# A change to a kernel

A Trainium2 kernel in raw Bass. Each change is traced through the code before it is run; then its result is given, and at the end why.

## The inputs

The reference program's inputs, by name, type and shape:

~~~text
x: float32 [4, 256, 256]
fside_BxS2xS2_0: float32 [4, 256, 256]
ctx_1024: float32 [4, 256, 128]
L0_attn_w_kv_a: float32 [256, 320]
L0_attn_q_a_gamma: float32 [192]
L0_attn_w_qb: float32 [192, 3072]
L0_attn_kv_a_gamma: float32 [64]
L0_attn_w_kvb: float32 [64, 4096]
L0_attn_w_o: float32 [2048, 256]
L0_ffn_router_w: float32 [32, 256]
L0_ffn_e_bias: float32 [32]
L0_ffn_W_gate: float32 [32, 256, 128]
L0_ffn_W_up: float32 [32, 256, 128]
L0_ffn_W_down: float32 [32, 128, 256]
L0_ffn_shared_gate: float32 [256, 256]
L0_ffn_shared_up: float32 [256, 256]
L0_ffn_shared_down: float32 [256, 256]
~~~

## The kernel

This version passes the check below. Parts that the changes do not touch are left out, as marked.

~~~python
from contextlib import ExitStack
import concourse.bass as bass
from concourse import mybir
ALU = mybir.AluOpType
ACT = mybir.ActivationFunctionType
AX = mybir.AxisListType
F32 = mybir.dt.float32
BF16 = mybir.dt.bfloat16
U32 = mybir.dt.uint32
P = 128
B, S, D = 4, 256, 256
NT = B * S // P
NJ = S // P
KD = D // P
NH, DN, DR, DV, QL, KL = 16, 128, 64, 128, 192, 64
DQK = KL + DR
HC = 4
GH = 4
NHU = B * NH
E, TOPK, NG, TKG = 32, 4, 8, 3
EG = E // NG
CAP = 40
SLOTS = E * CAP
NS = SLOTS // P
XG = 4
NG_E = E // XG
XR = 64
I = 128
WE = 2 * KD * I + D
SM_SCALE = 1.0 / float(DN + DR) ** 0.5
EPS_LN, EPS_RMS, EPS_Q, QMAX = 1e-5, 1e-6, 1e-6, 127.0
ROUND = 12582912.0
NOSLOT = 4096.0
BANK_S, BANK_PT, BANK_O, BANK_Q, BANK_W = 0, 2, 3, 4, 5
NBANK = 8
NW = NBANK - BANK_W
C_ID, C_MASK, C_TRI, C_COS, C_SIN, C_I32, C_I8, C_SLOT0 = 0, 128, 256, 384, 512, 640, 672, 680
NCONST = 712
SLOTS_A, SLOTS_B, SLOTS_C = 9, 10, 5
NHOME = SLOTS_A + SLOTS_B + SLOTS_C
CROSS_AND_ROUTE = (
    ("x_stats", 0), ("x_norm", 2), ("x_T", 4), ("x_smooth", 2), ("x_scale", 1), ("x_back", 4), ("x_qscale", 1),
    ("x_round", 2), ("x_qT", 4), ("x_mm", 3), ("x_tanh", 1), ("x_gate", 1), ("x_smooth2", 2), ("x_scale2", 1),
    ("x_back2", 4), ("x_qscale2", 1), ("x_round2", 2), ("x_qT2", 4), ("x_mm2", 3), ("r_stats", 0), ("r_norm", 2),
    ("r_T", 4), ("r_logit", 3), ("r_groups", 1), ("r_best", 1), ("r_choose", 1), ("r_weights", 1), ("r_pos", 4),
    ("r_slots", 1)) + tuple((f"scatter{i}", 4) for i in range(NJ * TOPK))
def plan():
    places = [[] for _ in range(4 * NHU + 200)]
    steps = [("setup",), ("ln1_stats", 0), ("ln1_norm", 0), ("hT", 0), ("hT", 1), ("fused", 0), ("fused", 1),
             ("prepT", 0), ("latents", 0), ("prepT", 1), ("latents", 1), ("latT", 0), ("prepM", 0),
             ("prepT", 2), ("latT", 1), ("prepT", 3), ("prepT", 4), ("prepM", 1), ("prepT", 5), ("prepT", 6),
             ("prepM", 2), ("prepT", 7), ("ln1_stats", 1), ("ln1_norm", 1), ("prepM", 3)]
    for p, at in ((4, 0), (5, 3), (6, 9), (7, 13)):
        places[at].append(("prepT", 2 * p))
        places[at + 1].append(("prepT", 2 * p + 1))
        places[at + 3].append(("prepM", p))
    for b, at in ((1, 6), (2, 36), (3, 50)):
        if b > 1:
            places[at - 4].append(("ln1_stats", b))
            places[at - 2].append(("ln1_norm", b))
        for t in (2 * b, 2 * b + 1):
            for kind, gap in (("hT", 0), ("fused", 2), ("latents", 5), ("latT", 8)):
                places[at + gap].append((kind, t))
            at += 5
    units = [(NJ * b + j, c) for b in range(B) for c in range(NH // HC) for j in range(NJ)]
    ahead = 3
    for u in units[:ahead]:
        steps += [("q",) + u, ("rope",) + u, ("qT",) + u]
    for b in range(B):
        at = 4 * (NH * (b + 1) + 3) + 2 if b < B - 1 else 4 * NHU
        places[at].append(("y", 2 * b))
        places[at + 2].append(("y_add", 2 * b))
        places[at + 4].append(("y", 2 * b + 1))
        places[at + 5].append(("y_add", 2 * b + 1))
        at += 2
        at += 4
        for kind, gap in CROSS_AND_ROUTE:
            at += gap if b < B - 1 else min(gap, 2)
            places[at].append(("scatter", b, int(kind[-1])) if kind[:-1] == "scatter" else (kind, b))
        places[4 * (NH * b + (15 if b else 2)) + 3].append(("wx", b))
    places[4 * 5 + 1].append(("rwT",))
    for i in range(3):
        places[4 * (6 + i) + 1].append(("shT", i))
    steps += [("attention",)]
    for hn in range(NHU):
        steps.append(("scores", hn))
        steps += places[4 * hn]
        if hn >= 2:
            steps.append(("probsT", hn - 2))
        steps += places[4 * hn + 1]
        u = hn // 2 + ahead
        if u < len(units) and hn % 2 == 0:
            steps.append(("q",) + units[u])
        steps += places[4 * hn + 2]
        if u < len(units) and hn % 2 == 0:
            steps.append(("rope",) + units[u])
        if hn >= 4 and hn % 2 == 0:
            steps.append(("pv", hn // 2 - 2))
        steps += places[4 * hn + 3]
        if u < len(units) and hn % 2 == 1:
            steps.append(("qT",) + units[u])
    steps += [("probsT", NHU - 2), ("pv", NHU // 2 - 2), ("probsT", NHU - 1), ("pv", NHU // 2 - 1), ("tail",)]
    fill = [(f"s{i}", bb) for bb in range(B - 1) for i in range(2)]
    at = 0
    for i, place in enumerate(places[4 * NHU:]):
        steps += place
        at += 1
        if i > 20 and i % 7 == 0 and fill:
            steps.append(fill.pop(0))
    assert not fill
    steps += [("s0", B - 1), ("s1", B - 1)]
    steps += [("xpT", i) for i in range(NS // 2)]
    for g in range(NG_E + 2):
        if g < NG_E:
            steps.append(("gate_up", g))
        if 0 < g <= NG_E:
            steps.append(("hidT", g - 1))
        if g > 1:
            steps.append(("down", g - 2))
    for t in range(NT):
        steps.append(("combine", t))
    return steps
ITEMS = {
    "hT": [("hT", 1)], "fused": [("fused", 1)], "latT": [("latT", 1)],
    "prepT": [("prepT", 1)], "prepM": [("prepM", 1)],
    "q": [("q", 1)], "qT": [("qT", 1)], "y": [("y", 1)],
    "wx": [("fsT", 1), ("cxT", 1)], "rwT": [("rwT", 1)], "shT": [("shT", 1)],
    "x_T": [("xT", 1)], "x_back": [("xs", 1), ("ws", 1)], "x_qT": [("xqT", 1), ("xb", 1)],
    "x_mm": [("h1", 1)], "x_back2": [("as", 1)], "x_qT2": [("aqT", 1), ("wb", 1)], "x_mm2": [("h2", 1)],
    "r_T": [("h3T", 1)], "r_logit": [("logit", 1)], "r_pos": [("pos", 1)],
    "s0": [("sg", 1), ("su", 1)], "s1": [("sd", 1)],
    "xpT": [("xpT", 1)], "gate_up": [("gu", 1)], "hidT": [("hidT", 1)], "down": [("dn", 1)],
}
class Ring:
    def __init__(self, steps):
        self.at = {}
        filled, emptied, n = [0] * NBANK, [0] * NBANK, 0
        ring = list(range(NBANK))
        self.before_attention = None
        for step in steps:
            if step[0] == "attention":
                self.before_attention = list(emptied)
                ring = list(range(BANK_W, NBANK))
            elif step[0] == "tail":
                ring = list(range(NBANK))
            for name, empties in ITEMS.get(step[0], []):
                if name in ("q", "qT"):
                    k = BANK_Q
                else:
                    k = ring[n % len(ring)]
                    n += 1
                self.at[(name,) + step[1:]] = (k, emptied[k], filled[k] + 1, emptied[k] + empties)
                filled[k] += 1
                emptied[k] += empties
def decoder_layer(nc, x, fside, ctx_w, w_kv_a, q_gamma, w_qb, kv_gamma, w_kvb, w_o, router_w, e_bias,
                  w_gate, w_up, w_down, sh_gate, sh_up, sh_down, consts, out):
    steps = plan()
    ring = Ring(steps)
    xp_dram = nc.dram_tensor("expert_rows", (SLOTS, D), F32, kind="Internal").ap()
    y_dram = nc.dram_tensor("expert_out", (E * XR, D), F32, kind="Internal").ap()
    with ExitStack() as stack:
        def sb(name, shape, dt=F32):
            return stack.enter_context(nc.sbuf_tensor(name, shape, dt))
        def sem(name):
            return stack.enter_context(nc.semaphore(name))
        psum = stack.enter_context(nc.psum_tensor("psum", [P, NBANK, 512], F32))
        ps_pt = psum[:, BANK_PT, :]
# ... lines 168 to 179 left out
        w_mo = sb("w_folded_out", [P, NH // 2, D])
# ... lines 181 to 183 left out
        shT = sb("shared_wT", [P, 3, KD, D])
# ... lines 185 to 192 left out
        qT = reg_b[:, 4096:6144].rearrange("p (c h t) -> p c h t", c=2, h=HC)
        wf0 = reg_c[:, 0:2048].rearrange("p (h m) -> p h m", h=NH)
        wf1 = reg_c[0:64, 2048:4096].rearrange("p (h m) -> p h m", h=NH)
        oT = reg_g[:, :].rearrange("p (b i t) -> p b i t", b=2, i=NH // 2)
        xpT = reg_g[:, 0:KD * (SLOTS + XR - CAP)].rearrange("p (k s) -> p k s", k=KD)
# ... lines 198 to 203 left out
        def home(e):
            s = e % NHOME
            if s < SLOTS_A:
                r, o = reg_a, s * WE
            elif s < SLOTS_A + SLOTS_B:
                r, o = reg_b, (s - SLOTS_A) * WE
            else:
                r, o = reg_c, (s - SLOTS_A - SLOTS_B) * WE
            return r[:, o:o + WE]
        def gate_up_of(e):
            return home(e)[:, 0:2 * KD * I].rearrange("p (k m) -> p k m", k=KD)
        def down_of(e):
            return home(e)[:, 2 * KD * I:WE]
# ... lines 217 to 220 left out
        probsT = reg_t[:, 1152:2688].rearrange("p (u q) -> p u q", u=4)
# ... lines 222 to 260 left out
        h3T = sb("h_moeT", [P, B, KD, S])
# ... lines 262 to 290 left out
        sg = {n: sem(n) for n in names}
# ... lines 292 to 295 left out
        def c_(o, n):
            return cst[:, o:o + n]
        ident = c_(C_ID, P)
        def bank(item):
            return psum[:, ring.at[item][0], :]
        def wait_empty(eng, item):
            k, before, _, _ = ring.at[item]
            if before:
                eng.wait_ge(bank_emptied[k], before)
        def wait_filled(eng, item):
            k, _, filled, _ = ring.at[item]
            eng.wait_ge(bank_filled[k], filled)
        def wait_emptied(eng, item):
            k, _, _, after = ring.at[item]
            eng.wait_ge(bank_emptied[k], after)
        def fills(ins, item):
            ins.then_inc(bank_filled[ring.at[item][0]], 1)
        def empties(ins, item):
            ins.then_inc(bank_emptied[ring.at[item][0]], 1)
        step_no = {}
        for step in steps:
# ... lines 317 to 319 left out
        def nth(*step):
            return step_no[step][1]
        q_order = [step for step in steps if step[0] == "qT"]
        @block.sync
        def _(sp):
            def load_expert(e):
                s = ld_experts[e // XG]
                w = gate_up_of(e)
                sp.dma_start(w[:, :, 0:I], w_gate[e].rearrange("(k p) i -> p k i", p=P)).then_inc(s, 16)
                sp.dma_start(w[:, :, I:], w_up[e].rearrange("(k p) i -> p k i", p=P)).then_inc(s, 16)
                sp.dma_start(down_of(e), w_down[e]).then_inc(s, 16)
# ... lines 331 to 368 left out
            for e in range(SLOTS_A + SLOTS_B, NHOME):
                load_expert(e)
            sp.wait_ge(sg["scores_ready"], NHU)
            for e in range(SLOTS_A + 5, SLOTS_A + 8):
                load_expert(e)
            for b in range(B):
                sp.wait_ge(scattered[b], 16 * NJ * TOPK)
            for i in range(NS // 2):
                sp.dma_start(rows[:, 2 * i:2 * i + 2, :],
# ... lines 378 to 380 left out
            def store_outputs(i):
                wait_emptied(sp, ("dn", i))
                sp.dma_start(yv[:, 2 * i:2 * i + 2, :], ybuf[:, i % 3, :].rearrange("p (i d) -> p i d", i=2)
                             ).then_inc(y_stored[i], 16)
            for e in range(NHOME, E):
                if (e - NHOME) % XG == 0:
                    wait_filled(sp, ("dn", (e - NHOME) // XG))
                load_expert(e)
                if (e - NHOME) % XG == XG - 1:
# ... lines 390 to 398 left out
        def _(pe):
            def mm(out_, lhsT, rhs, first=True, last=True):
                return nc.tensor.matmul(out_, lhsT, rhs, start=first, stop=last)
            def mm_halves(out_, lhsT, rhs, first=True, last=True):
                h = P // 2
                mm(out_[0:h], lhsT[:, 0:h], rhs, first, last)
                return mm(out_[h:P], lhsT[:, h:P], rhs, first, last)
            def turn(out_, in_, idn=None):
                return nc.tensor.transpose(out_, in_, ident if idn is None else idn)
            def bf(item):
                return bank(item).bitcast(BF16)
            for step in steps:
# ... lines 411 to 437 left out
                elif kind == "prepT":
                    h, = a
                    if h % (NH // 2) == 0:
                        pe.wait_ge(ld_fold[h // (NH // 2)], 16 * 4)
                    wait_empty(pe, step)
                    turn(bank(step)[:, 0:P], wq0[:, h, :])
# ... lines 444 to 480 left out
                elif kind == "scores":
# ... lines 482 to 486 left out
                    if n % HC == 0:
                        for j in range(NJ):
                            wait_emptied(pe, ("qT", NJ * b + j, n // HC))
                    if hn >= 2:
                        pe.wait_ge(sg["exp_done"], hn - 1)
                    o = psum[:, BANK_S + hn % 2, :]
                    q = qT[:, (hn // HC) % 2, n % HC, :]
                    mm(o[:, 0:P], id_bf[:], mask_bf[:], True, False)
                    mm(o[0:64, 0:64], q[:, 0:64], kT[:, b, 0:64], False, True)
                    mm(o[64:P, 0:P], q[:, 64:P], kT[:, b, 0:P], False, True)
                    mm(o[:, P:3 * P], q[:, P:2 * P], kT[:, b, :], True, False)
                    mm(o[:, 2 * P:3 * P], id_bf[:], mask_bf[:], False, True).then_inc(sg["scores_ready"], 1)
                elif kind == "probsT":
                    hn, = a
                    pe.wait_ge(sg["probs_normed"], hn + 1)
                    if hn >= 1:
                        pe.wait_ge(sg["probsT_copied"], hn)
                    for i in range(3):
                        last = turn(ps_pt[:, i * P:(i + 1) * P], probs[:, hn % 3, i * P:(i + 1) * P])
                    last.then_inc(sg["probsT_done"], 1)
                elif kind == "pv":
                    pr, = a
                    b = pr // (NH // 2)
                    pe.wait_ge(sg["probsT_copied"], 2 * pr + 2)
                    if pr % 2 == 0 and pr:
                        pe.wait_ge(sg["heads_copied"], pr // 2)
                    c0 = (pr % 2) * S
                    for i in range(2):
                        mm(ps_o[i * KL:(i + 1) * KL, c0:c0 + S], kv[:, 2 * b, 0:KL],
                           probsT[:, (2 * pr + i) % 4, 0:2 * P], True, False)
                    for i in range(2):
                        last = mm(ps_o[i * KL:(i + 1) * KL, c0 + P:c0 + S], kv[:, 2 * b + 1, 0:KL],
                                  probsT[:, (2 * pr + i) % 4, 2 * P:3 * P], False, True)
                    last.then_inc(sg["heads_done"], 1)
                elif kind == "tail":
                    pe.wait_ge(sg["exp_done"], NHU)
                    pe.wait_ge(sg["probsT_copied"], NHU)
                    pe.wait_ge(sg["heads_copied"], NHU // GH)
                elif kind == "y":
                    t, = a
                    pe.wait_ge(sg["heads_copied"], (NH // GH) * (t // NJ + 1))
                    wait_empty(pe, step)
                    for i in range(NH // 2):
                        last = mm(bank(step)[:, 0:D], oT[:, (t // NJ) % 2, i, (t % 2) * P:(t % 2 + 1) * P], w_mo[:, i, :], i == 0, i == NH // 2 - 1)
                    fills(last, step)
                elif kind == "wx":
                    b, = a
                    item = ("fsT", b)
                    if b == 0:
                        pe.wait_ge(ld["fs"], 16)
                        pe.wait_ge(ld["cx"], 16)
                    wait_empty(pe, item)
                    for k in range(KD):
                        for o in range(2):
                            last = turn(bank(item)[:, k * 256 + o * P:k * 256 + (o + 1) * P],
                                        fs[:, b, o, k * P:(k + 1) * P])
                    fills(last, item)
# ... lines 544 to 548 left out
                elif kind == "rwT":
# ... lines 550 to 553 left out
                    fills(last, step)
                elif kind == "shT":
                    i, = a
                    if i == 0:
# ... lines 558 to 649 left out
                elif kind == "r_T":
                    b, = a
                    item = ("h3T", b)
                    pe.wait_ge(sg["h_ready"], nth("r_stats", b) + 1)
                    wait_empty(pe, item)
# ... lines 655 to 658 left out
                    fills(last, item)
                elif kind == "r_logit":
                    b, = a
                    item = ("logit", b)
                    wait_emptied(pe, ("rwT",))
                    wait_emptied(pe, ("h3T", b))
                    wait_empty(pe, item)
                    for j in range(NJ):
                        for k in range(KD):
                            last = mm_halves(bank(item)[:, j * E:(j + 1) * E], h3T[:, b, k, j * P:(j + 1) * P],
                                      rwT[:, k, :], k == 0, k == KD - 1)
                    fills(last, item)
                elif kind == "r_pos":
                    b, = a
                    item = ("pos", b)
                    pe.wait_ge(sg["chosen_ready"], b + 1)
                    wait_empty(pe, item)
                    for j in range(NJ):
                        t = NJ * b + j
                        last = mm(bank(item)[:, j * E:(j + 1) * E], tri_bf[:], chosen[:, t, :], True, t == 0)
                        for tt in range(t):
                            last = mm(bank(item)[:, j * E:(j + 1) * E], ones_bf[:], chosen[:, tt, :],
                                      False, tt == t - 1)
                    fills(last, item)
                elif kind == "s0":
                    b, = a
                    for i, name in enumerate(("sg", "su")):
                        item = (name, b)
                        wait_emptied(pe, ("shT", i))
                        wait_emptied(pe, ("h3T", b))
                        wait_empty(pe, item)
                        for oh_ in range(2):
                            for k in range(KD):
                                last = mm(bank(item)[:, oh_ * 256:(oh_ + 1) * 256],
                                          shT[:, i, k, oh_ * P:(oh_ + 1) * P], h3T[:, b, k, :], k == 0, k == KD - 1)
                        fills(last, item)
                elif kind == "s1":
                    b, = a
                    item = ("sd", b)
                    wait_emptied(pe, ("shT", 2))
                    wait_emptied(pe, ("su", b))
                    wait_empty(pe, item)
                    for j in range(NJ):
                        for k in range(2):
                            last = mm(bank(item)[:, j * 256:(j + 1) * 256], act_s[:, b % 2, k, j * P:(j + 1) * P],
                                      shT[:, 2, k, :], k == 0, k == 1)
                    fills(last, item)
                elif kind == "xpT":
                    i, = a
                    pe.wait_ge(ld_rows[i], 16)
# ... lines 709 to 714 left out
                elif kind == "gate_up":
                    g, = a
                    item = ("gu", g)
                    pe.wait_ge(ld_experts[g], 16 * 3 * XG)
                    for i in range((g * XG * CAP) // 256, min(-(-((g + 1) * XG * CAP + XR - CAP) // 256), NS // 2)):
                        wait_emptied(pe, ("xpT", i))
                    if g == 0:
                        pe.wait_ge(sg["padding_ready"], 1)
                    wait_empty(pe, item)
                    for pair in range(XG // 2):
                        for k in range(KD):
                            for side in range(2):
                                e = g * XG + 2 * pair + side
                                last = mm(bank(item)[side * XR:(side + 1) * XR, pair * 256:(pair + 1) * 256],
                                          xpT[:, k, e * CAP:e * CAP + XR], gate_up_of(e)[:, k, :],
# ... lines 730 to 751 left out
        def _(act):
            def copy(out_, in_, scale=1.0):
                return nc.scalar.activation(out_, in_, ACT.Copy, scale=scale)
            for step in steps:
# ... lines 756 to 780 left out
                elif kind == "prepT" and a[0] % 2 == 0:
                    h, = a
                    wait_filled(act, step)
                    if h >= 4:
                        wait_filled(act, ("prepM", h // 2 - 2))
                    empties(copy(wT[:, h % 4, :], bank(step)[:, 0:320]), step)
                elif kind == "q":
                    t, c = a
# ... lines 789 to 792 left out
                    if u >= 2:
                        act.wait_ge(sg["rope_added"], u - 1)
                    empties(copy(qs[:, u % 2], bank(step), SM_SCALE), step)
                elif kind == "qT":
                    t, c = a
                    b = t // NJ
                    wait_filled(act, step)
                    C = (NH // HC) * b + c
                    if C >= 2:
                        act.wait_ge(sg["scores_ready"], HC * (C - 1))
                    empties(copy(qT[:, C % 2, :, (t % 2) * P:(t % 2 + 1) * P],
                                 bank(step).rearrange("p (h m) -> p h m", h=HC)), step)
                elif kind == "scores":
                    hn, = a
                    act.wait_ge(sg["max_ready"], hn + 1)
                    if hn >= 3:
                        act.wait_ge(sg["probsT_done"], hn - 2)
                    s = psum[:, BANK_S + hn % 2, :]
                    nc.scalar.activation(probs[:, hn % 3, 0:P], s[:, 0:P], ACT.Exp, bias=nmax[:, hn, 0:1],
                                         accum_out=sums[:, hn, 0:1])
                    nc.scalar.activation(probs[:, hn % 3, P:3 * P], s[:, P:3 * P], ACT.Exp, bias=nmax[:, hn, 1:2],
                                         accum_out=sums[:, hn, 1:2]).then_inc(sg["exp_done"], 1)
                elif kind == "pv" and a[0] % 2 == 1:
                    pr, = a
                    b, i0 = pr // (NH // 2), (pr % (NH // 2)) - 1
                    act.wait_ge(sg["heads_done"], pr + 1)
                    if b >= 2 and i0 == 0:
                        for j in range(NJ):
                            wait_filled(act, ("y", NJ * (b - 2) + j))
                    if b == 1 and i0 == 0:
                        act.wait_ge(sg["xp_zeroed"], 16 * (NS // 2))
                    copy(oT[:, b % 2, i0:i0 + 2, :].rearrange("p i t -> p (i t)"), ps_o
                         ).then_inc(sg["heads_copied"], 1)
                elif kind == "wx":
                    b, = a
                    if b >= 1:
                        act.wait_ge(sg["scaledT_w"], b)
                        act.wait_ge(sg["scaledT_c"], b)
                    wait_filled(act, ("fsT", b))
                    empties(copy(fsT[:], bank(("fsT", b))), ("fsT", b))
                    wait_filled(act, ("cxT", b))
                    empties(copy(cxT[:], bank(("cxT", b))[:, 0:256]), ("cxT", b))
                elif kind == "rwT":
                    wait_filled(act, step)
                    empties(copy(rwT[:].rearrange("p k e -> p (k e)"), bank(step)[:, 0:KD * E]), step)
                elif kind == "shT":
                    i, = a
                    wait_filled(act, step)
                    empties(copy(shT[:, i].rearrange("p k d -> p (k d)"), bank(step)), step)
                elif kind == "x_scale":
                    b, = a
                    act.wait_ge(sg["smooth_ready"], b + 1)
# ... lines 845 to 874 left out
                elif kind == "x_scale2":
                    b, = a
                    act.wait_ge(sg["smooth_ready2"], b + 1)
                    wait_filled(act, ("xs", b))
                    copy(xsT[:, 0:256], gu[:, 3, :], sm[:, b, 22:23]).then_inc(sg["scaledT_a"], 1)
                elif kind == "x_qscale2":
                    b, = a
# ... lines 882 to 884 left out
                    for i in range(4):
                        last = copy(f[:, i * P:(i + 1) * P], bank(("as", b))[:, i * P:(i + 1) * P],
                                    sm[:, b, 27 + i:28 + i])
                    empties(last, ("as", b))
                elif kind == "x_qT2":
                    b, = a
                    wait_filled(act, ("aqT", b))
                    wait_filled(act, ("h1", b))
                    empties(copy(qTs[:].rearrange("p a d -> p (a d)")[:, 0:512],
                                 bank(("aqT", b)).bitcast(BF16)[:, 0:512]), ("aqT", b))
                    wait_filled(act, ("wb", b))
                    empties(copy(sbc[:, 1, :], bank(("wb", b))[:, 0:256]), ("wb", b))
                elif kind == "r_T":
                    b, = a
                    wait_filled(act, ("h3T", b))
                    empties(copy(h3T[:, b].rearrange("p k t -> p (k t)"), bank(("h3T", b))), ("h3T", b))
                elif kind == "r_logit":
                    b, = a
                    wait_filled(act, ("logit", b))
                    if b >= 1:
                        act.wait_ge(sg["weights_ready"], b)
                    empties(nc.scalar.activation(sc[:, 0, :], bank(("logit", b))[:, 0:NJ * E], ACT.Exp, scale=-1.0),
                            ("logit", b))
                elif kind == "s0":
                    b, = a
                    wait_filled(act, ("sg", b))
                    if b >= 1:
                        wait_emptied(act, ("su", b - 1))
                    nc.scalar.activation(es[:, 0, :], bank(("sg", b)), ACT.Tanh, scale=0.5
                                         ).then_inc(sg["shared_tanh"], 1)
                elif kind == "xpT" and a[0] % 2 == 0:
                    i, = a
                    wait_filled(act, step)
                    empties(copy(xpT[:, :, i * 256:(i + 1) * 256],
                                 bank(step).rearrange("p (k s) -> p k s", k=KD)), step)
                elif kind == "gate_up":
                    g, = a
                    wait_filled(act, ("gu", g))
                    if g >= 2:
                        wait_emptied(act, ("gu", g - 2))
# ... lines 925 to 928 left out
                elif kind == "hidT":
                    g, = a
                    wait_filled(act, step)
                    if g >= 2:
                        wait_filled(act, ("dn", g - 2))
                    empties(copy(hET[:, g % 2, :], bank(step)[:, 0:256]), step)
                elif kind == "down":
                    g, = a
                    wait_filled(act, ("dn", g))
                    if g >= 3:
                        act.wait_ge(y_stored[g - 3], 16)
                    empties(copy(ybuf[:, g % 3, :], bank(("dn", g))), ("dn", g))
        @block.vector
        def _(dve):
            v = nc.vector
            chain = [0]
            def link(ins):
                chain[0] += 1
                ins.then_inc(sg["dve_chain"], 1)
                dve.wait_ge(sg["dve_chain"], chain[0])
            def normalise(hn):
                dve.wait_ge(sg["exp_done"], hn + 1)
                link(v.reciprocal(rsum[:, hn, :], sums[:, hn, :]))
                pr = probs[:, hn % 3, :]
                v.tensor_scalar(pr[:, 0:P], pr[:, 0:P], rsum[:, hn, 0:1], None, ALU.mult)
                v.tensor_scalar(pr[:, P:3 * P], pr[:, P:3 * P], rsum[:, hn, 1:2], None, ALU.mult
                                ).then_inc(sg["probs_normed"], 1)
            def ln_stats(tag, b):
                for j in range(NJ):
                    link(v.bn_stats(stats[:, j, :], xres[:, NJ * b + j, :]))
                for j in range(NJ):
                    last = v.bn_aggr(mv[:, tag, NJ * b + j, :], stats[:, j, :])
                last.then_inc(sg["ln_stats"], 1)
            def ln_normalise(tag, b, i, dst):
                dve.wait_ge(sg["ln_rstd"], i + 1)
                for j in range(NJ):
                    t = NJ * b + j
                    last = v.tensor_scalar(dst(j), xres[:, t, :], mv[:, tag, t, 0:1], rstd[:, tag, t:t + 1],
                                           ALU.subtract, ALU.mult)
                last.then_inc(sg["h_ready"], 1)
            for step in steps:
# ... lines 970 to 1015 left out
                elif kind == "prepM":
# ... lines 1017 to 1020 left out
                    v.tensor_copy(wf1[:, 2 * p:2 * p + 2, 0:KL],
                                  pb[0:64, 128:256].rearrange("p (h m) -> p h m", h=2))
                    empties(v.tensor_copy(w_mo[:, p, :], pb[:, 256:512]), step)
                elif kind == "rope":
                    t, c = a
# ... lines 1026 to 1040 left out
                    hn, = a
                    if hn >= 1:
                        normalise(hn - 1)
                    dve.wait_ge(sg["scores_ready"], hn + 1)
                    s = psum[:, BANK_S + hn % 2, :]
                    v.tensor_reduce(nmax[:, hn, 0:1], s[:, 0:P], AX.X, ALU.max, negate=True)
                    v.tensor_reduce(nmax[:, hn, 1:2], s[:, P:3 * P], AX.X, ALU.max, negate=True
                                    ).then_inc(sg["max_ready"], 1)
                elif kind == "probsT":
                    hn, = a
                    if hn == NHU - 2:
                        normalise(NHU - 1)
                    dve.wait_ge(sg["probsT_done"], hn + 1)
                    if hn >= 4:
                        dve.wait_ge(sg["heads_done"], hn // 2 - 1)
                    v.tensor_copy(probsT[:, hn % 4, :], ps_pt[:, 0:384]).then_inc(sg["probsT_copied"], 1)
                elif kind == "y_add":
                    t, = a
                    item = ("y", t)
                    wait_filled(dve, item)
                    empties(v.tensor_tensor(xres[:, t, :], bank(item)[:, 0:D], xres[:, t, :], ALU.add), item)
                    if t == NT - 1:
                        v.memset(xpT[:, :, SLOTS:], 0.0).then_inc(sg["padding_ready"], 1)
                elif kind == "wx":
                    b, = a
                    wait_emptied(dve, ("fsT", b))
                    v.tensor_reduce(rden[:, b, 0:2], fsT[:].rearrange("p (k o) -> p k o", k=KD), AX.X, ALU.max,
                                    apply_absolute_value=True)
# ... lines 1069 to 1072 left out
                elif kind == "x_stats":
# ... lines 1074 to 1076 left out
                    ln_stats(1, b)
                elif kind == "x_norm":
                    b, = a
                    if b >= 1:
                        wait_filled(dve, ("xT", b - 1))
                    ln_normalise(1, b, nth("x_stats", b), lambda j: h2[:, j, :])
                elif kind == "x_T":
                    b, = a
                    item = ("xT", b)
# ... lines 1086 to 1176 left out
                elif kind == "r_norm":
                    b, = a
                    if b >= 2:
                        dve.wait_ge(scattered[b - 2], 16 * NJ * TOPK)
                        wait_filled(dve, ("h3T", b - 2))
                    ln_normalise(2, b, nth("r_stats", b), lambda j: h3[:, b % 2, j, :])
                elif kind == "r_groups":
# ... lines 1184 to 1245 left out
                elif kind == "r_weights":
# ... lines 1247 to 1258 left out
                    link(v.tensor_scalar(ws_, ws_, 2.5, None, ALU.mult))
                    v.tensor_tensor(wk, wk, ws_.rearrange("p (j o) -> p j o", o=1).broadcast_to([P, NJ, TOPK]),
                                    ALU.mult).then_inc(sg["weights_ready"], 1)
                elif kind == "r_slots":
                    b, = a
                    item = ("pos", b)
                    wait_filled(dve, item)
                    pos = bank(item)[:, 0:NJ * E]
                    oh4 = oh.rearrange("p (j k e) -> p j k e", j=NJ, k=TOPK)
                    ohp4 = ohp.rearrange("p (j k e) -> p j k e", j=NJ, k=TOPK)
                    v.tensor_scalar(rt[:, 0, :], pos, float(CAP), NOSLOT, ALU.is_ge, ALU.mult)
                    empties(v.tensor_tensor(
                        rt[:, 1, :].rearrange("p (j e) -> p j e", j=NJ), pos.rearrange("p (j e) -> p j e", j=NJ),
# ... lines 1272 to 1274 left out
                    link(v.tensor_tensor(
                        ohp4, oh4, rt[:, 2, :].rearrange("p (j o e) -> p j o e", j=NJ, o=1
                                                         ).broadcast_to([P, NJ, TOPK, E]), ALU.mult))
                    sl = slotf[:, 1, :]
                    link(v.tensor_reduce(sl.rearrange("p (j k) -> p j k", j=NJ), ohp4, AX.X, ALU.add))
                    tt = slice(NJ * b, NJ * (b + 1))
                    v.tensor_copy(scat[:, tt, :].rearrange("p j k -> p (j k)"), sl)
                    link(v.tensor_scalar(slotf[:, 3, :], sl, float(SLOTS - 1), None, ALU.min))
                    v.scalar_tensor_tensor(gath[:, tt, :].rearrange("p j k -> p (j k)"),
                                           tif[:].rearrange("p j k -> p (j k)"), float(XR - CAP), slotf[:, 3, :],
                                           ALU.mult, ALU.add)
                    link(v.tensor_scalar(slotf[:, 2, :], sl, float(SLOTS), None, ALU.is_lt))
                    dve.wait_ge(sg["weights_ready"], b + 1)
                    v.tensor_tensor(wtok[:, tt, :].rearrange("p j k -> p (j k)"), slotf[:, 0, :], slotf[:, 2, :],
                                    ALU.mult).then_inc(sg["slots_ready"], 1)
                elif kind == "s0":
                    b, = a
                    dve.wait_ge(sg["shared_tanh"], b + 1)
                    empties(v.scalar_tensor_tensor(es[:, 1, :], es[:, 0, :], 1.0, bank(("sg", b)),
                                                   ALU.add, ALU.mult), ("sg", b))
                    wait_emptied(dve, ("sg", b))
                    wait_filled(dve, ("su", b))
                    if b >= 2:
                        wait_filled(dve, ("sd", b - 2))
                    empties(v.scalar_tensor_tensor(act_s[:, b % 2].rearrange("p k t -> p (k t)"), es[:, 1, :], 0.5,
                                                   bank(("su", b)), ALU.mult, ALU.mult), ("su", b))
                elif kind == "s1":
                    b, = a
                    item = ("sd", b)
                    wait_filled(dve, item)
                    xb = xres[:, NJ * b:NJ * (b + 1), :].rearrange("p j d -> p (j d)")
                    empties(v.tensor_tensor(xb, bank(item), xb, ALU.add), item)
                elif kind == "xpT" and a[0] % 2 == 1:
                    i, = a
                    wait_filled(dve, step)
                    empties(v.tensor_copy(xpT[:, :, i * 256:(i + 1) * 256],
                                          bank(step).rearrange("p (k s) -> p k s", k=KD)), step)
                elif kind == "gate_up":
                    g, = a
# ... lines 1314 to 1323 left out
                elif kind == "combine":
                    t, = a
                    if t == 0:
                        for b in range(B):
                            wait_emptied(dve, ("sd", b))
                    for k in range(TOPK):
                        n = (t % 2) * TOPK + k
                        dve.wait_ge(gathered[n], 16 * (t // 2 + 1))
                        ins = v.scalar_tensor_tensor(xres[:, t, :], gbuf[:, n, :], wtok[:, t, k:k + 1],
# ... lines 1333 to 1337 left out
        def _(pool):
            g = nc.gpsimd
            chain = [0]
            def link(ins):
                chain[0] += 1
                ins.then_inc(sg["pool_chain"], 1)
                pool.wait_ge(sg["pool_chain"], chain[0])
            for step in steps:
# ... lines 1346 to 1380 left out
                elif kind == "scatter":
                    b, i = a
                    if i == 0:
                        pool.wait_ge(sg["slots_ready"], b + 1)
                        if b == 0:
                            pool.wait_ge(sg["xp_zeroed"], 16 * (NS // 2))
                    j, k = i // TOPK, i % TOPK
                    g.indirect_dma_start(
# ... lines 1389 to 1391 left out
                elif kind == "combine":
# ... lines 1393 to 1398 left out
                    for k in range(TOPK):
                        n = (t % 2) * TOPK + k
                        g.indirect_dma_start(
                            out=gbuf[:, n, :], out_offset=None, in_=y_dram,
                            in_offset=bass.IndirectOffsetOnAxis(ap=gath[:, t, k:k + 1], axis=0),
                            bounds_check=E * XR - 1, oob_is_err=False).then_inc(gathered[n], 16)
def shape_constants():
    import numpy as np
# ... lines 1407 to 1422 left out
_INS = ['x', 'fside_BxS2xS2_0', 'ctx_1024', 'L0_attn_w_kv_a', 'L0_attn_q_a_gamma', 'L0_attn_w_qb',
        'L0_attn_kv_a_gamma', 'L0_attn_w_kvb', 'L0_attn_w_o', 'L0_ffn_router_w', 'L0_ffn_e_bias', 'L0_ffn_W_gate',
        'L0_ffn_W_up', 'L0_ffn_W_down', 'L0_ffn_shared_gate', 'L0_ffn_shared_up', 'L0_ffn_shared_down']
def kernel(**inputs):
# ... lines 1427 to 1434 left out
    for name, a in given.items():
        arrays[f"in_{name}_dram"] = a
        args.append(nc.dram_tensor(f"in_{name}_dram", a.shape, _mybir.dt.from_np(a.dtype), kind="ExternalInput").ap())
    args.append(nc.dram_tensor("out_0_dram", (B, S, D), F32, kind="ExternalOutput").ap())
# ... lines 1439 to 1442 left out
~~~

## The check

Each version is built for the chip and then run in the instruction-level simulator with its race detector on. The run must end, and the outputs must be finite and agree with the reference within bounds. A version can fail by a data race, a semaphore race, a deadlock, NaN or inf, wrong values, a read of memory that it has not written, or a refusal by the build. The simulator fills memory that was never written with NaN and refuses most reads of bytes that still belong to an earlier tile.

## Change 1, to the kernel above

~~~diff
--- before.py
+++ after.py
@@ -33,6 +33,7 @@
 NOSLOT = 4096.0
 BANK_S, BANK_PT, BANK_O, BANK_Q, BANK_W = 0, 2, 3, 4, 5
 NBANK = 8
+PT_DVE = 0
 NW = NBANK - BANK_W
 C_ID, C_MASK, C_TRI, C_COS, C_SIN, C_I32, C_I8, C_SLOT0 = 0, 128, 256, 384, 512, 640, 672, 680
 NCONST = 712
@@ -66,18 +67,25 @@
     ahead = 3
     for u in units[:ahead]:
         steps += [("q",) + u, ("rope",) + u, ("qT",) + u]
+    def late(kind, b):
+        return ("scatter", b, int(kind[7:])) if kind.startswith("scatter") else (kind, b)
     for b in range(B):
-        at = 4 * (NH * (b + 1) + 3) + 2 if b < B - 1 else 4 * NHU
-        places[at].append(("y", 2 * b))
+        places[4 * (NH * b + (13 if b else 2)) + 3].append(("wx", b))
+        if b == B - 1:
+            break
+        at = 4 * (NH * (b + 1) + 3) + 2
+        places[at].append(("y_first", 2 * b))
+        places[at].append(("y_last", 2 * b))
         places[at + 2].append(("y_add", 2 * b))
-        places[at + 4].append(("y", 2 * b + 1))
+        places[at + 4].append(("y_first", 2 * b + 1))
+        places[at + 4].append(("y_last", 2 * b + 1))
         places[at + 5].append(("y_add", 2 * b + 1))
-        at += 2
-        at += 4
+        at += 6
         for kind, gap in CROSS_AND_ROUTE:
-            at += gap if b < B - 1 else min(gap, 2)
-            places[at].append(("scatter", b, int(kind[-1])) if kind[:-1] == "scatter" else (kind, b))
-        places[4 * (NH * b + (15 if b else 2)) + 3].append(("wx", b))
+            at += gap if b < B - 2 else min(gap, 3)
+            if b == B - 2 and kind.startswith("scatter"):
+                break
+            places[at].append(late(kind, b))
     places[4 * 5 + 1].append(("rwT",))
     for i in range(3):
         places[4 * (6 + i) + 1].append(("shT", i))
@@ -99,18 +107,30 @@
         steps += places[4 * hn + 3]
         if u < len(units) and hn % 2 == 1:
             steps.append(("qT",) + units[u])
-    steps += [("probsT", NHU - 2), ("pv", NHU // 2 - 2), ("probsT", NHU - 1), ("pv", NHU // 2 - 1), ("tail",)]
-    fill = [(f"s{i}", bb) for bb in range(B - 1) for i in range(2)]
-    at = 0
-    for i, place in enumerate(places[4 * NHU:]):
-        steps += place
-        at += 1
-        if i > 20 and i % 7 == 0 and fill:
-            steps.append(fill.pop(0))
-    assert not fill
-    steps += [("s0", B - 1), ("s1", B - 1)]
-    steps += [("xpT", i) for i in range(NS // 2)]
+    b = B - 1
+    steps += [("probsT", NHU - 2), ("pv", NHU // 2 - 2), ("y_first", 2 * b), ("probsT", NHU - 1),
+              ("y_first", 2 * b + 1), ("pv", NHU // 2 - 1), ("tail",), ("y_last", 2 * b), ("y_last", 2 * b + 1),
+              ("y_add", 2 * b), ("y_add", 2 * b + 1)]
+    fill = {
+        "x_T": [("s_gate", 0), ("s_up", 0)], "x_smooth": [("s_silu", 0)], "x_scale": [("s_mul", 0)],
+        "x_back": [("s_down", 0), ("s_gate", 1)], "x_round": [("s_silu", 1)],
+        "x_mm": [("s_up", 1), ("s_gate", 2)], "x_smooth2": [("s_add", 0)], "x_scale2": [("s_mul", 1)],
+        "x_back2": [("s_down", 1)], "x_round2": [("s_silu", 2), ("s_add", 1)],
+        "x_mm2": [("s_up", 2)], "r_norm": [("s_mul", 2)], "r_logit": [("s_down", 2), ("s_gate", 3)],
+        "r_pos": [("s_up", 3)],
+        "r_slots": [("s_add", 2), ("s_silu", 3), ("s_mul", 3), ("s_down", 3), ("s_add", 3)]}
+    scatters = [("scatter", b - 1, i) for i in range(NJ * TOPK)]
+    for kind, _ in CROSS_AND_ROUTE:
+        steps.append(late(kind, b))
+        if kind in ("x_norm", "x_smooth", "x_scale", "x_qscale", "x_round", "x_qT", "x_smooth2", "x_scale2"):
+            steps.append(scatters.pop(0))
+        steps += fill.get(kind, [])
+    assert not scatters
+    turned = 0
     for g in range(NG_E + 2):
+        while turned < min(-(-((g + 1) * XG * CAP + XR - CAP) // (2 * P)), NS // 2):
+            steps.append(("xpT", turned))
+            turned += 1
         if g < NG_E:
             steps.append(("gate_up", g))
         if 0 < g <= NG_E:
@@ -123,12 +143,12 @@
 ITEMS = {
     "hT": [("hT", 1)], "fused": [("fused", 1)], "latT": [("latT", 1)],
     "prepT": [("prepT", 1)], "prepM": [("prepM", 1)],
-    "q": [("q", 1)], "qT": [("qT", 1)], "y": [("y", 1)],
+    "q": [("q", 1)], "qT": [("qT", 1)], "y_first": [("y", 1)],
     "wx": [("fsT", 1), ("cxT", 1)], "rwT": [("rwT", 1)], "shT": [("shT", 1)],
     "x_T": [("xT", 1)], "x_back": [("xs", 1), ("ws", 1)], "x_qT": [("xqT", 1), ("xb", 1)],
     "x_mm": [("h1", 1)], "x_back2": [("as", 1)], "x_qT2": [("aqT", 1), ("wb", 1)], "x_mm2": [("h2", 1)],
     "r_T": [("h3T", 1)], "r_logit": [("logit", 1)], "r_pos": [("pos", 1)],
-    "s0": [("sg", 1), ("su", 1)], "s1": [("sd", 1)],
+    "s_gate": [("sg", 1)], "s_up": [("su", 1)], "s_down": [("sd", 1)],
     "xpT": [("xpT", 1)], "gate_up": [("gu", 1)], "hidT": [("hidT", 1)], "down": [("dn", 1)],
 }
 class Ring:
@@ -522,13 +542,19 @@
                     pe.wait_ge(sg["exp_done"], NHU)
                     pe.wait_ge(sg["probsT_copied"], NHU)
                     pe.wait_ge(sg["heads_copied"], NHU // GH)
-                elif kind == "y":
+                elif kind in ("y_first", "y_last"):
                     t, = a
-                    pe.wait_ge(sg["heads_copied"], (NH // GH) * (t // NJ + 1))
-                    wait_empty(pe, step)
-                    for i in range(NH // 2):
-                        last = mm(bank(step)[:, 0:D], oT[:, (t // NJ) % 2, i, (t % 2) * P:(t % 2 + 1) * P], w_mo[:, i, :], i == 0, i == NH // 2 - 1)
-                    fills(last, step)
+                    item = ("y", t)
+                    n = NH // 2 - 2
+                    quads = (NH // GH) * (t // NJ) + (NH // GH - 1 if kind == "y_first" else NH // GH)
+                    pe.wait_ge(sg["heads_copied"], quads)
+                    if kind == "y_first":
+                        wait_empty(pe, item)
+                    for i in range(n) if kind == "y_first" else range(n, NH // 2):
+                        last = mm(bank(item)[:, 0:D], oT[:, (t // NJ) % 2, i, (t % 2) * P:(t % 2 + 1) * P],
+                                  w_mo[:, i, :], i == 0, i == NH // 2 - 1)
+                    if kind == "y_last":
+                        fills(last, item)
                 elif kind == "wx":
                     b, = a
                     item = ("fsT", b)
@@ -680,19 +706,19 @@
                             last = mm(bank(item)[:, j * E:(j + 1) * E], ones_bf[:], chosen[:, tt, :],
                                       False, tt == t - 1)
                     fills(last, item)
-                elif kind == "s0":
-                    b, = a
-                    for i, name in enumerate(("sg", "su")):
-                        item = (name, b)
-                        wait_emptied(pe, ("shT", i))
-                        wait_emptied(pe, ("h3T", b))
-                        wait_empty(pe, item)
-                        for oh_ in range(2):
-                            for k in range(KD):
-                                last = mm(bank(item)[:, oh_ * 256:(oh_ + 1) * 256],
-                                          shT[:, i, k, oh_ * P:(oh_ + 1) * P], h3T[:, b, k, :], k == 0, k == KD - 1)
-                        fills(last, item)
-                elif kind == "s1":
+                elif kind in ("s_gate", "s_up"):
+                    b, = a
+                    i = ("s_gate", "s_up").index(kind)
+                    item = (("sg", "su")[i], b)
+                    wait_emptied(pe, ("shT", i))
+                    wait_emptied(pe, ("h3T", b))
+                    wait_empty(pe, item)
+                    for oh_ in range(2):
+                        for k in range(KD):
+                            last = mm(bank(item)[:, oh_ * 256:(oh_ + 1) * 256],
+                                      shT[:, i, k, oh_ * P:(oh_ + 1) * P], h3T[:, b, k, :], k == 0, k == KD - 1)
+                    fills(last, item)
+                elif kind == "s_down":
                     b, = a
                     item = ("sd", b)
                     wait_emptied(pe, ("shT", 2))
@@ -812,6 +838,12 @@
                                          accum_out=sums[:, hn, 0:1])
                     nc.scalar.activation(probs[:, hn % 3, P:3 * P], s[:, P:3 * P], ACT.Exp, bias=nmax[:, hn, 1:2],
                                          accum_out=sums[:, hn, 1:2]).then_inc(sg["exp_done"], 1)
+                elif kind == "probsT" and a[0] % 2 != PT_DVE:
+                    hn, = a
+                    act.wait_ge(sg["probsT_done"], hn + 1)
+                    if hn >= 4:
+                        act.wait_ge(sg["heads_done"], hn // 2 - 1)
+                    copy(probsT[:, hn % 4, :], ps_pt[:, 0:384]).then_inc(sg["probsT_copied"], 1)
                 elif kind == "pv" and a[0] % 2 == 1:
                     pr, = a
                     b, i0 = pr // (NH // 2), (pr % (NH // 2)) - 1
@@ -905,7 +937,7 @@
                         act.wait_ge(sg["weights_ready"], b)
                     empties(nc.scalar.activation(sc[:, 0, :], bank(("logit", b))[:, 0:NJ * E], ACT.Exp, scale=-1.0),
                             ("logit", b))
-                elif kind == "s0":
+                elif kind == "s_gate":
                     b, = a
                     wait_filled(act, ("sg", b))
                     if b >= 1:
@@ -1050,10 +1082,11 @@
                     hn, = a
                     if hn == NHU - 2:
                         normalise(NHU - 1)
-                    dve.wait_ge(sg["probsT_done"], hn + 1)
-                    if hn >= 4:
-                        dve.wait_ge(sg["heads_done"], hn // 2 - 1)
-                    v.tensor_copy(probsT[:, hn % 4, :], ps_pt[:, 0:384]).then_inc(sg["probsT_copied"], 1)
+                    if hn % 2 == PT_DVE:
+                        dve.wait_ge(sg["probsT_done"], hn + 1)
+                        if hn >= 4:
+                            dve.wait_ge(sg["heads_done"], hn // 2 - 1)
+                        v.tensor_copy(probsT[:, hn % 4, :], ps_pt[:, 0:384]).then_inc(sg["probsT_copied"], 1)
                 elif kind == "y_add":
                     t, = a
                     item = ("y", t)
@@ -1287,18 +1320,20 @@
                     dve.wait_ge(sg["weights_ready"], b + 1)
                     v.tensor_tensor(wtok[:, tt, :].rearrange("p j k -> p (j k)"), slotf[:, 0, :], slotf[:, 2, :],
                                     ALU.mult).then_inc(sg["slots_ready"], 1)
-                elif kind == "s0":
+                elif kind == "s_silu":
                     b, = a
                     dve.wait_ge(sg["shared_tanh"], b + 1)
                     empties(v.scalar_tensor_tensor(es[:, 1, :], es[:, 0, :], 1.0, bank(("sg", b)),
                                                    ALU.add, ALU.mult), ("sg", b))
+                elif kind == "s_mul":
+                    b, = a
                     wait_emptied(dve, ("sg", b))
                     wait_filled(dve, ("su", b))
                     if b >= 2:
                         wait_filled(dve, ("sd", b - 2))
                     empties(v.scalar_tensor_tensor(act_s[:, b % 2].rearrange("p k t -> p (k t)"), es[:, 1, :], 0.5,
                                                    bank(("su", b)), ALU.mult, ALU.mult), ("su", b))
-                elif kind == "s1":
+                elif kind == "s_add":
                     b, = a
                     item = ("sd", b)
                     wait_filled(dve, item)
~~~

### Trace

1. The hunks in order.
 - Constant `PT_DVE = 0`.
 - `plan()`: `wx` moves to head 13. `y` splits into `y_first`/`y_last`. Batch 2 uses `min(gap, 3)` and stops at its scatters. Batch 3 is emitted after attention.
 - Tail of `plan()`: the loop over `places[4 * NHU:]` is removed. A `fill` table, a `scatters` list and interleaved `xpT` steps take its place.
 - `ITEMS`: `y_first`, `s_gate`, `s_up`, `s_down` allocate the banks of y, sg, su, sd.
 - PE: `y` is split over `w_mo` chunks 0..5 and 6..7; s0 is split and s1 becomes `s_down`.
 - ACT: copies odd `probsT` from bank 2 and increments `probsT_copied`; `s_gate` takes over from s0.
 - DVE: copies only even `probsT`; s0 becomes `s_silu` and `s_mul`, s1 becomes `s_add`.

2. Shared semaphore `probsT_copied`. Two engines now increment it. Can ACT's copy 1 land before DVE's copy 0? ACT waits `probsT_done >= 2`. PE issues turn 1 only after `pe.wait_ge(sg["probsT_copied"], 1)`, so copy 0 has finished. For hn = 33, turn 33 needs 33 copies, and copy 33 needs turn 33. The last, hn = 63 on ACT, follows 63 copies. The increments form one chain. Bank 2 is rewritten only after its reader has finished.

3. The `probsT` slot. Copy hn = 5 writes slot 1, last read by pv 0. ACT waits `heads_done >= 5 // 2 - 1 = 1`, which is pv 0. hn = 63 waits for 30, which is pv 29, the reader of slots 2 and 3. This closes. PSUM as ACT input and SBUF as output are legal.

4. Split y. For t = 6, `quads = 4*3 + 3 = 15`. The fifteenth head copy is pr = 29, with i0 = 4, so oT chunks 4 and 5 exist. pv 29 is emitted at hn = 62, before `y_first`. `y_last` waits for 16 and reads chunks 6 and 7. Does another group enter the open bank? Ring items 6 and 7 are consecutive allocations over banks 5..7, hence distinct banks, and no ring item falls between `y_first` and `y_last`. The start flag is set at i = 0 only and stop at i = 7 only. Nothing fails here.

5. Placement of batch 2. `at = 4 * (NH * 3 + 3) + 2 = 4*51 + 2 = 206`; after `at += 6` it is 212. With gaps capped at 3, the x steps land as follows: x_stats 212, x_norm 214, x_T 217, x_smooth 219, x_scale 220, x_back 223, x_qscale 224, x_round 226, x_qT 229, x_mm 232, x_tanh 233, x_gate 234, x_smooth2 236, x_scale2 237, x_back2 240, x_qscale2 241, x_round2 243, x_qT2 246, x_mm2 249. Then r_stats 249, r_norm 251, r_T 254, r_logit 257, r_groups 258, r_best 259, r_choose 260, r_weights 261, r_pos 264, r_slots 265.

6. Which places are emitted? The head loop reads `places[4*hn]` to `places[4*hn + 3]` for hn up to 63, so the last index is 255. The removed lines `for i, place in enumerate(places[4 * NHU:])` were the only reader of 256 onward. Is anything re-emitting batch 2's router? After attention, `late(kind, b)` runs with b = 3 only, and only the scatters use b - 1. So r_logit, r_groups, r_best, r_choose, r_weights, r_pos and r_slots of batch 2 never exist.

7. Consequence for counts. `weights_ready` is incremented once per r_weights, now for batches 0, 1 and 3. ACT in `r_logit` of batch 3 executes `act.wait_ge(sg["weights_ready"], b)` with b = 3. Only 2 increments come before it, and the third is DVE's r_weights(3), which uses that very batch's scores. PE's r_pos(3) likewise waits `chosen_ready >= 4` when only three batches choose. Pool's first `scatter` of batch 2 waits `slots_ready >= 3`, with 2 reached before r_slots(3), and r_slots(3) itself waits for pos(3). No increment breaks these waits.

8. Do the shared-expert fill steps hold by themselves? ACT in `s_gate` b waits `wait_emptied(act, ("su", b - 1))`, and `su` is emptied by `s_mul`.
 - s_gate 1 (after x_back) needs s_mul 0 (after x_scale): earlier, fine.
 - s_gate 2 sits after x_mm and needs s_mul 1, which sits after x_scale2.
 - s_gate 3 (after r_logit) needs s_mul 2 (after r_norm): fine.

9. Follow s_gate 2. ACT's order is x_mm, s_gate 2, x_tanh. DVE's order is x_gate, x_smooth2, s_add 0, x_scale2, s_mul 1. ACT stops at s_gate 2 until s_mul 1. DVE reaches s_mul 1 only past x_gate, which by its name consumes the tanh that ACT issues in the later x_tanh step. Those two handlers are in the omitted lines, but only ACT evaluates tanh, so this looks like a second cycle, met earlier in the run. Before the change, s0 for batch b had tanh, silu and multiply in one step, so no such inversion existed.

10. Remaining places. The es[:,1] rewrite order is s_mul 0, s_silu 1, s_mul 1, s_silu 2, s_mul 2, s_silu 3, all on DVE in that order. s_down follows its s_mul for each b. For `xpT` before gate_up: g = 0 gives ceil((160+24)/256) = 1 tile, g = 7 gives min(ceil(1304/256), 5) = 5, matching the waits in gate_up. These close.

11. Could the build refuse first? An omitted handler that looks up `ring.at` for ("logit", 2) or ("pos", 2) from another step would raise an error; the printed handlers look these up only inside their own batch's steps. That stays a small possibility.

12. Weighing. Step 7's stall rests wholly on printed lines and holds on every schedule. Step 9's likely comes sooner and has the same form. Both are waits that are never met, so no wrong value reaches an output. The forecast is a deadlock.

Verdict before the run: it deadlocks (chance of passing: 2 in 100).

### Result

The version deadlocked.

~~~text
DeadlockException: Deadlock detected!
simulate(): machine quiescent with 7 timeline(s) still parked — deadlock:
  Core 0: DVE waits for PL, PL waits for DVE.
  Core 0: DVE is stuck at I-4876 (TensorScalarPtr, kernel.py:1127): smooth_root (Sem165) is 3 and must be >= 4. PL I-5397 (TensorTensor, kernel.py:1409) would add 1, but comes 2 instructions after I-5394, where PL is stuck.
  Core 0: PL is stuck at I-5394 (RegisterMove, just before kernel.py:1423): slots_ready (Sem180) is 2 and must be >= 3. DVE I-5039 (TensorTensor, kernel.py:1321) would add 1, but comes 94 instructions after I-4876, where DVE is stuck.
  Core 0: ACT is stuck at I-3370 (EventSemaphore, just before kernel.py:780): smooth_ready (Sem166) is 3 and must be >= 4. DVE I-4878 (Reciprocal, kernel.py:1128) would add 1, but comes 1 instruction after I-4876, where DVE is stuck.
  Core 0: SP is stuck at I-169 (EventSemaphore, just before kernel.py:397): scattered2 (Sem191) is 0 and must be >= 128. PL I-5395 (DMACopy, kernel.py:1423) would add 16, but comes 1 instruction after I-5394, where PL is stuck; 7 more instructions would add to it.
  Core 0: PE is stuck at I-2149 (EventSemaphore, just before kernel.py:427): bank_emptied1 (Sem137) is 3 and must be >= 4. ACT I-3372 (Activation, kernel.py:780) would add 1, but comes 2 instructions after I-3370, where ACT is stuck; 6 more instructions would add to it.
~~~

## Trying a fix

Steps 6 and 7 found it: batch 2's `r_slots` is never emitted, so PL stays at `slots_ready` 2 of 3, and DVE at `smooth_root` 3 of 4. Places must end by 255; a cap of 2 gives exactly that. Step 9's likely inversion needs `sg`, not `su`.

~~~diff
--- before.py
+++ after.py
@@ -83,5 +83,5 @@
         at += 6
         for kind, gap in CROSS_AND_ROUTE:
-            at += gap if b < B - 2 else min(gap, 3)
+            at += gap if b < B - 2 else min(gap, 2)
             if b == B - 2 and kind.startswith("scatter"):
                 break
@@ -942,5 +942,5 @@
                     wait_filled(act, ("sg", b))
                     if b >= 1:
-                        wait_emptied(act, ("su", b - 1))
+                        wait_emptied(act, ("sg", b - 1))
                     nc.scalar.activation(es[:, 0, :], bank(("sg", b)), ACT.Tanh, scale=0.5
                                          ).then_inc(sg["shared_tanh"], 1)
~~~

From 212 the capped gaps put `r_logit` at 248, `r_pos` at 254 and `r_slots` at 255, the last place read, so every count is met. `s_silu` is the only printed reader of `es[:, 0, :]` and empties `sg`, so the new wait protects it and is met earlier. Left-out handlers could hide a tighter order among the split steps or the three ring banks; the printed order shows none, so a pass is expected. Chance of passing: 85 in 100.

The patched version passed the check.

The run confirms that the cap of 2 gets batch 2's router steps emitted and that the split schedule ends; the patched version was not run on a chip. The cap cures the lost steps and keeps every part of the change, giving up only batch 2's wider spacing. The `sg` hunk was not tested alone: whether `su` would deadlock there is not proven, since that reading guesses at the left-out `x_tanh` and `x_gate` handlers.

## Why change 1 failed

The deciding rule comes from the code and the message: an in-order queue cannot pass a wait whose increment depends on its own later work. Pool's scatter wait held up the later instruction that DVE needed, and DVE's next `slots_ready` increment lay behind that. Before the change, the loop over `places[4 * NHU:]` emitted whatever landed past the head loop, so no gap could lose a step. A chip would hang as well.

The trace in hindsight. The forecast of a deadlock was right, and steps 5 to 7 decided it: the places recount correctly, and step 7 names Pool's wait. False is the ranking: step 9 says its cycle is "met earlier in the run" and step 12 "likely comes sooner". Pool parks at the scatter right after `x_norm`, and the run stalls before any `s_gate` 2. Step 9 rested on left-out handlers, and no run reaches its cycle: the patched version no longer has that wait. The patched version keeps the split y, the shared `probsT_copied` and the `xpT` order, which supports steps 2, 3, 4 and 10 in the simulator.

To carry over. When a change moves steps among indexed places or removes the loop that drains the last ones, compute each last index against the range still emitted, then check every semaphore count that assumes one increment per batch.
